# A change to a kernel

A Trainium2 kernel in raw Bass. Each change is traced through the code before it is run; then its result is given, and at the end why.

## The inputs

From the reference program:

~~~python
kernel_name = 'mk_gnn_resnorm_d1_gnn_r32_ce6c53'
~~~

The reference program's inputs, by name, type and shape:

~~~text
x: float32 [3125, 128]
src: int32 [53125]
dst: int32 [53125]
edge_attr_64: float32 [53125, 64]
L0_gnn_u: float32 [1, 4]
L0_gnn_W1: float32 [192, 128]
L0_gnn_b1: float32 [128]
L0_gnn_g1: float32 [128]
L0_gnn_be1: float32 [128]
L0_gnn_W2: float32 [256, 256]
L0_gnn_b2: float32 [256]
L0_gnn_g2: float32 [256]
L0_gnn_be2: float32 [256]
L0_gnn_Wl: float32 [256, 128]
L0_gnn_bl: float32 [128]
~~~

## The kernel

This version passes the check below. Parts that the changes do not touch are left out, as marked.

~~~python
from contextlib import ExitStack
import concourse.bass as bass
from concourse import mybir
F32 = mybir.dt.float32
BF16 = mybir.dt.bfloat16
I32 = mybir.dt.int32
ALU = mybir.AluOpType
ACT = mybir.ActivationFunctionType
AX_X = mybir.AxisListType.X
P = 128
EPS = 1e-5
TINY = 1e-20
TILES = 4
GROUP = TILES * P
U = 4
KEEP = 3
WIN = 64
BEYOND = 64
WIDE = 256
def gnn_kernel(nc, x, src, dst, ea, W1, b1, g1, be1, W2, b2, g2, be2, Wl, bl, out):
    N, F = x.shape
    E, FE = ea.shape
    H2 = W2.shape[1] // P
    NT = 25
    PN = N // NT
    NG = (E + GROUP - 1) // GROUP
    NI = NG // U
    assert F == P and FE * 2 == P and NT * PN == N and NG == NI * U and H2 == 2
    LAST = E - (NG - 1) * GROUP
    LP = LAST // TILES
    LR = LAST - LP * TILES
    PAD = N
    YROWS = 25 * P
    NB = (N + WIDE) // WIDE
    NAGG = NB * WIDE
    assert NAGG >= N + WIN and NI % 2 == 0
    CH = 4 * PN
    CHUNKS = [(c, min(CH, N - c)) for c in range(0, N, CH)]
    NC = len(CHUNKS)
    DVE_MEAN = 2
    DVE_RELU = 6
    BATCH = [(t, min(4, NT - t)) for t in range(0, NT, 4)]
    DVE_NORM = [int(3 <= b < len(BATCH) - 1) for b in range(len(BATCH))]
    POOL_Z = list(range(1, len(BATCH) - 1))
    XLOADS = [BATCH[0:1], BATCH[1:2], BATCH[2:4], BATCH[4:]]
    YSAVES = [BATCH[0:2], BATCH[2:4], BATCH[4:6], BATCH[6:]]
    ytab = nc.dram_tensor("ytab", (YROWS, F), F32, kind="Internal").ap()
    h2x_dram = nc.dram_tensor("h2x_dram", (NT, P, H2 * PN), F32, kind="Internal").ap()
    spill = nc.dram_tensor("spill", (NI, P, TILES * F), F32, kind="Internal").ap()
    rc_dram = nc.dram_tensor("rc_dram", (N,), F32, kind="Internal").ap()
    hot_dram = nc.dram_tensor("hot_dram", (NI, P, U * TILES * WIN), BF16, kind="Internal").ap()
    ctx = ExitStack()
    with ctx:
        def sb(name, shape, dt=F32):
            return ctx.enter_context(nc.sbuf_tensor(name, shape, dt))
        def pb(name, shape):
            return ctx.enter_context(nc.psum_tensor(name, shape, F32))
        def sem(name):
            return ctx.enter_context(nc.semaphore(name))
        GF = TILES * F
# ... lines 61 to 74 left out
        srci = sb("srci", [P, TILES, NG], I32)
# ... lines 76 to 88 left out
        RCN = NI // 2 - 5
        RCP = (N - 1) // RCN // 8 * 8
        XTP = NT // RCN
        NODEIN = 16 * ((H2 + 1) * (RCN + 1) + 3 + 3 * H2)
        TAB = 16 * (len(YSAVES) + 1)
        ghot = work2[:, :, :].rearrange("p q w -> p (q w)")
        wsum = srci[:, :, :].rearrange("p j g -> p (j g)").bitcast(F32)[:, 0:U * WIN].rearrange(
            "p (q w) -> p q w", q=U)
        giota = hotb[:, :, :].rearrange("p q w -> p (q w)").bitcast(F32)
        at = NI * KEEP * GF
        def tail(n):
            nonlocal at
            at -= n
            return res[:, at:at + n]
# ... lines 103 to 114 left out
        def head(n):
            nonlocal near
            near += n
            return res[:, near - n:near]
# ... lines 119 to 135 left out
        mv2 = head(2 * H2)
        assert H2 * N + NT * F + (H2 + H2 + 1) * P <= 9 * KEEP * GF and near <= (NI - 3) * KEEP * GF
        w2x = agg[:, 0:H2 * P]
        h2x = agg[:, H2 * P:H2 * P + H2 * PN]
        assert NT == NI - 1 and all((i + 1) * KEEP * GF <= NI * KEEP * GF - N + i * PN for i in range(NT))
        psT = [pb(f"psT{i}", [P, 512]) for i in range(2)]
        psH = [pb(f"psH{i}", [P, GF]) for i in range(2)]
        psC = [pb(f"psC{i}", [P, GF]) for i in range(2)]
        psS = pb("psS", [P, 512])
        psX = pb("psX", [P, 512])
        psA = [psH[0], psH[1], psC[0], psC[1]]
        negu = psX[:, 0:F].unsqueeze(1).broadcast_to([P, TILES, F])
        BANK = [psT[0], psT[1], psS] + psA
        s_x = [sem(f"x_loaded{k}") for k in range(len(XLOADS))]
# ... lines 150 to 157 left out
        s_dv = sem("dve_chain")
        s_rowf = sem("rows_as_float")
        s_rowt = sem("rows_turned")
        s_idx = sem("indices_ready")
        s_xps = sem("x_turned_psum")
        s_xt = sem("xt_ready")
        s_yps = sem("y_psum")
        s_ysb = sem("y_ready")
        s_zr = sem("zeros_ready")
        s_tab = sem("table_written")
        x_ps = sem("w2_x_psum")
        x_out = sem("w2_x_copied")
        x_saved = sem("w2_x_saved")
        ea_loaded = [sem(f"ea_loaded{i}") for i in range(2)]
        ea_turned = sem("ea_turned")
        eat_ready = sem("eat_ready")
        prod_ready = sem("ea_product_ready")
        gathered = [sem(f"gathered{i}") for i in range(U)]
        h_ready = sem("h_ready")
        sq_ready = sem("sq_ready")
        h_summed = sem("h_summed")
        sq_summed = sem("sq_summed")
        s_folded = sem("sums_folded")
        spilled = sem("spilled")
        hotb_ready = sem("hotb_ready")
        cnt_ps = sem("cnt_psum_ready")
        cnt_added = sem("cnt_added")
        s_set = sem("memory_preset")
        s_bn1 = sem("bn1_chain")
        s_sqrt1 = sem("bn1_sqrt")
        s_uin = sem("diag_u_ready")
        s_ups = sem("u_spread")
        reload = sem("group_back")
        slot_passed = sem("slot_passed")
        hot_saved = sem("hot_saved")
        hot_back = [sem(f"hot_back{i}") for i in range(2)]
        sums_over = sem("sums_over")
# ... lines 195 to 227 left out
        s_z = sem("z_ready")
# ... lines 229 to 240 left out
        def c(i, n=1):
            return col[:, i:i + n]
        def resg(i, q):
            return res[:, bass.ds((i * KEEP + q) * GF, GF)]
        def slot(i, q):
            return resg(i, q) if q < KEEP else away
        def sq_fold(k):
            return sq[:, 0, k * F:(k + 1) * F]
        def tiles(g):
            return g.rearrange("p (j f) -> p j f", j=TILES)
        def first(i, q, back_by):
            return isinstance(i, int) and U * i + q < back_by
        def normalise(act, b, zv, zov):
            t0, n = BATCH[b]
            act.wait_ge(s_ln, b + 1)
            for t in range(t0, t0 + n - DVE_NORM[b]):
                act.activation(zov[:, t, :], zv[:, t, :], ACT.Identity, bias=nm3[0:PN, t:t + 1],
                               scale=rs3[0:PN, t:t + 1]).then_inc(s_zo, 1)
        def counts_out(q):
            q.dma_start(cntc[0:PN, :], cnt[0:1, 0:N]).then_inc(s_cc, 16)
        def counts_to_dram(q):
            q.wait_ge(s_rc, 2)
            q.dma_start(rc_dram.rearrange("(p t) -> p t", t=NT), cntc[0:PN, :]).then_inc(s_rcd, 16)
        def counts_back(q, k):
            q.dma_start(cnt[:, bass.ds(k * RCP, RCP)], rc_dram[bass.ds(k * RCP, RCP)].partition_broadcast(P)
                        ).then_inc(s_rcb, 16)
        def last_counts_back(q):
            q.dma_start(cnt[:, RCN * RCP:N], rc_dram[RCN * RCP:N].partition_broadcast(P)).then_inc(s_rcb, 16)
        def invert_counts(dve):
            dve.wait_ge(s_cc, 16)
            dve.tensor_scalar(cntc[0:PN, :], cntc[0:PN, :], 1.0, None, ALU.max).then_inc(s_rc, 1)
            dve.wait_ge(s_rc, 1)
            dve.reciprocal(cntc[0:PN, :], cntc[0:PN, :]).then_inc(s_rc, 1)
        def general(dve, resg):
# ... lines 275 to 283 left out
            dve.tensor_tensor(loc[:, :, :], loc[:, :, :],
                              psT[0][:, 0:NG].unsqueeze(1).broadcast_to([P, TILES, NG]), ALU.add).then_inc(g_iota, 1)
            with dve.Fori(0, NI) as i:
                for q in range(U):
# ... lines 288 to 294 left out
                    with dve.Fori(0, NB) as b:
# ... lines 296 to 300 left out
                        dve.wait_ge(g_hot, NB * g + b + 1)
                        dve.tensor_scalar(now, now, float(WIDE), None, ALU.add).then_inc(g_iota, 1)
                        dve.wait_ge(g_summed, NB * g + b + 1)
                        a = agg[:, bass.ds(b * WIDE, WIDE)]
                        n = cnt[:, bass.ds(b * WIDE, WIDE)]
                        dve.tensor_tensor(a, a, psH[0][:, 0:WIDE], ALU.add)
                        dve.tensor_tensor(n, n, psH[1][:, 0:WIDE], ALU.add).then_inc(g_added, 1)
                        dve.wait_ge(g_added, NB * g + b + 1)
            none = res[:, NI * KEEP * GF - NAGG:NI * KEEP * GF]
# ... lines 310 to 319 left out
        def _(sp):
            def load_lists():
                sp.wait_ge(s_rowset, 1)
                for r, d in ((srow, src), (drow, dst)):
                    sp.dma_start(r[0:NG - 1, :].bitcast(I32),
                                  d[0:(NG - 1) * GROUP].rearrange("(g e) -> g e", e=GROUP)).then_inc(s_rows, 16)
                    sp.dma_start(r[NG - 1:NG, 0:LAST].bitcast(I32),
                                  d[(NG - 1) * GROUP:E].rearrange("(g e) -> g e", g=1)).then_inc(s_rows, 16)
# ... lines 328 to 350 left out
            def load_ea(i, q):
                if not first(i, q, 2):
                    sp.wait_ge(ea_turned, U * i + q - 1)
                s = ea_loaded[q % 2]
                sp.dma_start(ear[:, q % 2, :],
                             ea[bass.ds((i * U + q) * GROUP, GROUP), :].rearrange(
                                 "(p j) f -> p (j f)", j=TILES)).then_inc(s, 16)
# ... lines 358 to 381 left out
            sp.dma_start(ear[LP + 1:P, 1, :],
                         zr[n1:n1 + n2].rearrange("(p f) -> p f", f=TILES * FE)).then_inc(s, 16)
            sp.wait_ge(spilled, 16 * NI)
            sp.wait_ge(hot_saved, 16 * NI)
            sp.wait_ge(s_folded, 3)
            wide = sp.value_load(rowi[0:1, 0:1], min_val=0, max_val=N)
            def load_hot(i, par):
                sp.dma_start((hotb, hotb2)[par][:, :, :].rearrange("p q w -> p (q w)"),
                             hot_dram[bass.ds(i, 1), :, :].rearrange("a p w -> (a p) w")
                             ).then_inc(hot_back[par], 16)
            def load_back(i):
                sp.wait_ge(m_ready, U * i + 1)
                sp.sem_inc(slot_passed, 1)
                sp.wait_ge(reload, 16 * (i + 1))
                sp.sem_inc(slot_passed, 1)
                sp.dma_start(resg(i, 0), spill[bass.ds(i + 1, 1), :, :].rearrange("a p f -> (a p) f")
                             ).then_inc(reload, 16)
            h2v = h2.rearrange("p (h t c) -> p h t c", h=H2, t=NT)
            xnv2 = xn[0:PN, :].rearrange("p (t f) -> p t f", t=NT)
            def load_nodes(k, half):
                for h in range(H2 if half == 0 else 0):
                    sp.dma_start(h2v[:, h, bass.ds(k * XTP, XTP), :],
                                 h2x_dram[bass.ds(k * XTP, XTP), :, h * PN:(h + 1) * PN].rearrange("t p c -> p t c")
                                 ).then_inc(s_nodein, 16)
                if half == 1:
                    sp.dma_start(xnv2[:, bass.ds(k * XTP, XTP), :],
                                 x[bass.ds(k * XTP * PN, XTP * PN), :].rearrange("(t p) f -> p t f", p=PN)
                                 ).then_inc(s_nodein, 16)
                    counts_back(sp, k)
            def load_rest():
                last_counts_back(sp)
                for h in range(H2):
                    sp.dma_start(h2v[:, h, RCN * XTP:NT, :],
                                 h2x_dram[RCN * XTP:NT, :, h * PN:(h + 1) * PN].rearrange("t p c -> p t c")
                                 ).then_inc(s_nodein, 16)
                sp.dma_start(xnv2[:, RCN * XTP:NT, :],
                             x[RCN * XTP * PN:N, :].rearrange("(t p) f -> p t f", p=PN)).then_inc(s_nodein, 16)
            def load_weights():
                sp.dma_start(w2, W2[F:2 * F, :]).then_inc(s_nodein, 16)
                sp.dma_start(wl.rearrange("p (k c) -> p k c", k=H2), Wl.rearrange("(k p) c -> p k c", k=H2)
                             ).then_inc(s_nodein, 16)
                sp.dma_start(blr[0:PN, :], bl.partition_broadcast(PN)).then_inc(s_nodein, 16)
            with sp.If(wide < WIN):
                load_hot(0, 0)
                sp.dma_start(back, spill[0, :, :]).then_inc(reload, 16)
# ... lines 427 to 430 left out
                def load_step(i, par):
                    sp.wait_ge(hotf_ready, U * (i - 1))
                    sp.sem_inc(slot_passed, 1)
                    load_hot(i, par)
                    load_back(i - 1)
# ... lines 436 to 438 left out
                sp.wait_ge(s_rcd, 16)
                with sp.Fori(2, 5) as k:
                    for par in range(2):
                        load_step(2 * k + par, par)
                load_weights()
                with sp.Fori(5, NI // 2) as k:
                    for par in range(2):
                        load_step(2 * k + par, par)
                        load_nodes(k - 5, par)
                load_rest()
            with sp.Else():
                sp.dma_start(back, spill[0, :, :]).then_inc(g_back, 16)
                with sp.Fori(1, NI) as i:
                    sp.wait_ge(g_m, U * i)
                    sp.sem_inc(slot_passed, 1)
                    sp.dma_start(back, spill[bass.ds(i, 1), :, :].rearrange("a p f -> (a p) f")
                                 ).then_inc(g_back, 16)
                sp.wait_ge(g_m, NG)
# ... lines 457 to 459 left out
                sp.wait_ge(s_rcd, 16)
                with sp.Fori(0, RCN) as k:
                    for half in range(2):
                        load_nodes(k, half)
# ... lines 464 to 475 left out
        def _(pool):
            pool.memset(srow.bitcast(I32), PAD)
            pool.memset(drow.bitcast(I32), PAD).then_inc(s_rowset, 1)
            pool.memset(ident[:, :], 0.0).then_inc(s_pool, 1)
            pool.wait_ge(s_pool, 1)
            pool.affine_select(out=ident[:, :], in_=ident[:, :], compare_op=ALU.not_equal, fill=1.0, base=0,
                               pattern=[[-1, P]], channel_multiplier=1).then_inc(s_ident, 1)
            pool.memset(zeros, 0.0).then_inc(s_zr, 1)
            pool.iota(iota[:, :], [[1, WIN]], base=0, channel_multiplier=0,
                      allow_small_or_imprecise_dtypes=True)
            pool.memset(onesb[:, :], 1.0)
            pool.memset(ones[:, :], 1.0)
            pool.memset(epsc[:, :], EPS)
            pool.memset(cnt[:, :], 0.0)
            pool.drain().then_inc(s_set, 1)
            pool.wait_ge(s_tab, TAB)
            pool.wait_ge(s_idx, 1)
            def gather(i, q):
                g = U * i + q
                if g >= U:
                    pool.wait_ge(h_ready, g - U + 1)
                if q == KEEP and i:
                    pool.wait_ge(spilled, 16 * i)
                    pool.wait_ge(sq_ready, g - U + 1)
                    pool.wait_ge(h_summed, g - U + 1)
                if i == NI - 1 and q == 0:
                    pool.wait_ge(x_ps, NT)
                rows = res[:, (i * KEEP + q) * GF:(i * KEEP + q + 1) * GF] if q < KEEP else away
                for j in range(TILES):
                    pool.indirect_dma_start(
                        rows[:, j * F:(j + 1) * F], None, ytab,
                        bass.IndirectOffsetOnAxis(ap=srci[:, j, g:g + 1], axis=0)
                    ).then_inc(gathered[q], 16)
            for i in range(NI):
                for q in range(U):
                    gather(i, q)
            def add_window(i, q):
                g = U * i + q
                base = nc.values_load(basei[0:1, bass.ds(g, 1)], engines=(mybir.EngineType.Pool,), min_val=0,
                                      max_val=N, skip_runtime_bounds_check_because="dst holds node numbers")
                pool.wait_ge(wsum_ready, g + 1)
                if not first(i, q, 1):
                    pool.wait_ge(agg_added, g)
                w = agg[:, bass.ds(base, WIN)]
                pool.tensor_tensor(w, w, wsum[:, q, :], ALU.add).then_inc(agg_added, 1)
            wide = pool.value_load(rowi[0:1, 0:1], min_val=0, max_val=N)
            pool.wait_ge(agg_set, 2)
            pool.tensor_scalar(agg[:, :], agg[:, :], c(C_U), -1.0, ALU.mult, ALU.mult).then_inc(agg_set, 1)
            pool.wait_ge(agg_set, 3)
            with pool.If(wide < WIN):
                for i in range(2):
                    for q in range(U):
                        add_window(i, q)
                with pool.Fori(1, NI // 2) as k:
                    for i in (2 * k, 2 * k + 1):
                        for q in range(U):
# ... lines 532 to 541 left out
            for t in range(NT):
                rows = xn[0:PN, t * F:(t + 1) * F]
                last = pool.tensor_tensor(rows, rows, blr[0:PN, :], ALU.add)
            last.then_inc(s_bl, 1)
            pool.wait_ge(s_bl, 2)
            for b in POOL_Z:
                t0, n = BATCH[b]
                zb = z[0:PN, t0 * F:(t0 + n) * F]
                pool.wait_ge(s_relu, b + 1)
                pool.tensor_tensor(zb, zb, xn[0:PN, t0 * F:(t0 + n) * F], ALU.add).then_inc(s_z, 1)
        @block.tensor
        def _(pe):
            pe.wait_ge(s_ident, 1)
            def turn_lists():
                pe.wait_ge(s_rowf, 2)
                for k, r in enumerate((srowf, drowf)):
                    rv = r[0:NG, :].rearrange("g (p j) -> g j p", j=TILES)
                    for j in range(TILES):
                        last = pe.transpose((psS, psX)[k][:, j * NG:(j + 1) * NG], rv[:, j, :], ident[0:NG, 0:NG])
                    last.then_inc(s_rowt, 1)
                pe.transpose(psT[0][0:1, 0:NG], rowst[0:NG, 0:1], ident[0:NG, 0:NG])
                pe.transpose(psT[1][0:1, 0:NG], rowst[0:NG, 2:3], ident[0:NG, 0:NG]).then_inc(s_rowt, 1)
            xv = xn0[0:PN, :].rearrange("p (t f) -> p t f", t=NT)
            xtv = xt0.rearrange("f (p t) -> f t p", t=NT)
            def turn_x(b):
                t0, n = BATCH[b]
                pe.wait_ge(s_x[next(k for k, part in enumerate(XLOADS) if BATCH[b] in part)], 16)
                if b >= 2:
                    pe.wait_ge(s_xt, b - 1)
                for t in range(n):
                    last = pe.transpose(psC[b % 2][:, t * PN:(t + 1) * PN], xv[:, t0 + t, :], ident[0:PN, 0:PN])
                last.then_inc(s_xps, 1)
            LISTS = len(BATCH) - 1
            turn_x(0)
            for b, (t0, n) in enumerate(BATCH):
                if b + 1 < len(BATCH):
                    turn_x(b + 1)
                pe.wait_ge(s_xt, b + 1)
                if b == 0:
                    pe.wait_ge(s_wsgn, 1)
                if b == LISTS:
                    turn_lists()
                if b >= 2:
                    pe.wait_ge(s_ysb, b - 1)
                for t in range(n):
                    last = pe.matmul(psH[b % 2][0:PN, t * F:(t + 1) * F], xtv[:, t0 + t, :], w1x[:, :],
                                     start=True, stop=True)
                last.then_inc(s_yps, 1)
            pe.wait_ge(s_idx, 1)
            pe.wait_ge(s_set, 1)
            pe.wait_ge(s_wsgn, 2)
            def product(i, q):
                g = U * i + q
                pe.wait_ge(ea_loaded[q % 2], 16 * (2 * i + q // 2 + 1) if not (isinstance(i, int) and g == NG - 1)
                           else 16 * (2 * i + q // 2 + 4))
                if not first(i, q, 2):
                    pe.wait_ge(eat_ready, g - 1)
                for b in range(2):
                    last = pe.transpose(psT[q % 2][:, b * P:(b + 1) * P], ear[:, q % 2, b * P:(b + 1) * P], ident[:, :])
                last.then_inc(ea_turned, 1)
                pe.wait_ge(eat_ready, g + 1)
                if not first(i, q, 2):
                    pe.wait_ge(h_ready, g - 1)
                for b in range(2):
                    last = pe.matmul(psH[q % 2][:, b * 2 * F:(b + 1) * 2 * F], eat[:, q % 2, b * P:(b + 1) * P],
                                     w1e[:, :, :].rearrange("p a f -> p (a f)"), start=True, stop=True)
                last.then_inc(prod_ready, 1)
            def counts(i, q):
                g = U * i + q
                pe.wait_ge(hotb_ready, g + 1)
                if not first(i, q, 2):
                    pe.wait_ge(cnt_added, g - 1)
                for j in range(TILES):
                    last = pe.matmul(psC[q % 2][:, 0:WIN], onesb[:, :], hotb[:, q, j * WIN:(j + 1) * WIN],
                                     start=(j == 0), stop=(j == TILES - 1))
                last.then_inc(cnt_ps, 1)
            def x_product(i):
                pe.wait_ge(cnt_added, U * i + 1)
                for h in range(H2):
                    last = pe.matmul(psC[0][:, h * PN:(h + 1) * PN], w2x[:, h * P:(h + 1) * P],
                                     xt0[:, bass.ds(i * PN, PN)], start=True, stop=True)
                last.then_inc(x_ps, 1)
            def edge_step(i):
                turned_out = not (isinstance(i, int) and i == NI - 1)
                for q in range(U):
                    product(i, q)
                    if q == 2 and turned_out:
                        pe.wait_ge(x_out, i + 1)
                    counts(i, q)
                    if q == 1 and turned_out:
                        x_product(i)
            edge_step(0)
            with pe.Fori(1, NI - 1) as i:
                edge_step(i)
            edge_step(NI - 1)
            for k in range(2):
                pe.wait_ge(s_folded, k + 1)
                last = pe.matmul(psT[0][:, k:k + 1], sq_fold(k), ones[:, :], start=True, stop=True)
            last.then_inc(s_folded, 1)
            pe.wait_ge(s_uin, 1)
            pe.matmul(psX[:, 0:F], work[:, 3, F:2 * F], work[:, 3, 0:F], start=True, stop=True).then_inc(s_ups, 1)
            wide = pe.value_load(rowi[0:1, 0:1], min_val=0, max_val=N)
            def window_sum(i, q):
                g = U * i + q
                pe.wait_ge(m_ready, g + 1)
                pe.wait_ge(hotf_ready, g + 1)
                if not first(i, q, 4):
                    pe.wait_ge(wsum_ready, g - 3)
                for j in range(TILES):
                    n = min(WIN + BEYOND, (TILES - j) * WIN)
                    last = pe.matmul(psA[q][:, 0:n], mx[:, q, j * F:(j + 1) * F], hotf[:, q, j * WIN:j * WIN + n],
                                     start=(j == 0), stop=(j == TILES - 1))
                last.then_inc(summed, 1)
            pe.wait_ge(cnt_added, NG)
            with pe.If(wide < WIN):
                for q in range(U):
                    window_sum(0, q)
                with pe.Fori(1, NI) as i:
                    for q in range(U):
                        window_sum(i, q)
            with pe.Else():
                pe.wait_ge(g_base, 1)
                pe.matmul(psT[0][:, 0:NG], work[0:1, 3, F:2 * F], work[0:1, 2, 0:NG], start=True,
                          stop=True).then_inc(g_base, 1)
                with pe.Fori(0, NG) as g:
                    with pe.Fori(0, NB) as b:
                        pe.wait_ge(g_m, g + 1)
                        pe.wait_ge(g_hot, NB * g + b + 1)
                        for j in range(TILES):
                            pe.matmul(psH[0][:, 0:WIDE], mx[:, 0, j * F:(j + 1) * F], ghot[:, j * WIDE:(j + 1) * WIDE],
                                      start=(j == 0), stop=(j == TILES - 1))
                        for j in range(TILES):
                            last = pe.matmul(psH[1][:, 0:WIDE], work[:, 3, F:2 * F],
                                             ghot[:, j * WIDE:(j + 1) * WIDE], start=(j == 0), stop=(j == TILES - 1))
                        last.then_inc(g_summed, 1)
            pe.wait_ge(s_w2s, 1)
            for h in range(H2):
                last = pe.matmul(psX[:, 2 * F + h:2 * F + h + 1], w2[:, h * P:(h + 1) * P], c(C_U), start=True,
                                 stop=True)
            last.then_inc(s_w2s, 1)
# ... lines 682 to 700 left out
                    for h in range(H2):
                        n0 = h * N + (t0 + t) * PN
                        last = pe.matmul(o, h2r[:, n0:n0 + PN], wl[:, h * F:(h + 1) * F], start=(h == 0),
                                         stop=(h == H2 - 1))
                last.then_inc(s_ops, 1)
        @block.scalar
        def _(act):
            act.dma_start(w1x[:, :], W1[0:F, :]).then_inc(s_w1x, 16)
            act.dma_start(gbc, g1.partition_broadcast(P)).then_inc(s_w1x, 16)
            for b, (t, n) in enumerate(BATCH):
                act.wait_ge(s_yps, b + 1)
                act.activation(ysb[0:PN, t * F:(t + n) * F], psH[b % 2][0:PN, 0:n * F], ACT.Copy).then_inc(s_ysb, 1)
            def turned(i, q):
                g = U * i + q
                act.wait_ge(ea_turned, g + 1)
                if not first(i, q, 2):
                    act.wait_ge(prod_ready, g - 1)
                act.activation(eat[:, q % 2, :], psT[q % 2][:, 0:2 * P], ACT.Copy).then_inc(eat_ready, 1)
            def squares(i, q):
                g = U * i + q
                act.wait_ge(h_ready, g + 1)
                if q == KEEP:
                    act.dma_start(spill[bass.ds(i, 1), :, :].rearrange("a p f -> (a p) f"), away).then_inc(spilled, 16)
                elif q == KEEP - 1:
                    act.wait_ge(hotb_ready, U * i + U)
                    act.dma_start(hot_dram[bass.ds(i, 1), :, :].rearrange("a p w -> (a p) w"),
                                  hotb[:, :, :].rearrange("p q w -> p (q w)")).then_inc(hot_saved, 16)
                if not first(i, q, 2):
                    act.wait_ge(sq_summed, g - 1)
                act.activation(sq[:, q % 2, :], slot(i, q), ACT.Square).then_inc(sq_ready, 1)
            def x_product_out(i):
                act.wait_ge(x_ps, i + 1)
                if not (isinstance(i, int) and i == 0):
                    act.wait_ge(x_saved, 16 * i)
                act.activation(h2x, psC[0][:, 0:H2 * PN], ACT.Copy).then_inc(x_out, 1)
                act.wait_ge(x_out, i + 1)
                act.dma_start(h2x_dram[bass.ds(i, 1), :, :].rearrange("a p c -> (a p) c"), h2x).then_inc(x_saved, 16)
            def edge_step(i):
                for q in range(U):
                    if q < U - 1:
                        turned(i, q + 1)
                    elif not (isinstance(i, int) and i == NI - 1):
                        turned(i + 1, 0)
                    squares(i, q)
                    if q == 1 and not (isinstance(i, int) and i == NI - 1):
                        x_product_out(i)
            act.wait_ge(s_idx, 1)
            turned(0, 0)
            edge_step(0)
            act.wait_ge(s_tab, TAB)
            with act.Fori(1, NI - 1) as i:
                edge_step(i)
            edge_step(NI - 1)
            act.wait_ge(s_bn1, 4)
            act.activation(c(C_SD), c(C_V), ACT.Sqrt).then_inc(s_sqrt1, 1)
            wide = act.value_load(rowi[0:1, 0:1], min_val=0, max_val=N)
            def hot_rows(i, q, par, uses):
                g = U * i + q
                if q == 0:
                    act.wait_ge(hot_back[par], 16 * uses)
                if not first(i, q, 4):
                    act.wait_ge(summed, g - 3)
                act.activation(hotf[:, q, :], (hotb, hotb2)[par][:, q, :], ACT.Copy).then_inc(hotf_ready, 1)
            def window_out(i, q):
                g = U * i + q
                act.wait_ge(summed, g + 1)
                if not first(i, q, 4):
                    act.wait_ge(agg_added, g - 3)
                act.activation(wsum[:, q, :], psA[q][:, 0:WIN], ACT.Copy).then_inc(wsum_ready, 1)
            def spread_step(i, par, uses):
                for q in range(U):
                    hot_rows(i, q, par, uses)
                    if q >= 2:
                        window_out(i, q - 2)
                    elif not (isinstance(i, int) and i == 0):
                        window_out(i - 1, q + 2)
            act.wait_ge(prod_ready, NG)
            with act.If(wide < WIN):
                for par in range(2):
                    spread_step(par, par, 1)
                with act.Fori(1, NI // 2) as k:
                    for par in range(2):
                        spread_step(2 * k + par, par, k + 1)
# ... lines 784 to 800 left out
            def relu(n):
                c0, cw = CHUNKS[n]
                for h in range(H2 if n >= DVE_RELU else 1):
                    act.activation(h2r[:, h * N + c0:h * N + c0 + cw], h2[:, h * N + c0:h * N + c0 + cw], ACT.Relu,
                                   bias=colh[:, 12 + h:13 + h], scale=colh[:, 10 + h:11 + h]).then_inc(s_h2r, 1)
# ... lines 806 to 815 left out
        def _(dve):
            chain = [0]
            def link(ins):
                chain[0] += 1
                ins.then_inc(s_dv, 1)
                dve.wait_ge(s_dv, chain[0])
            dve.memset(w1e[:, :, :], 0.0).then_inc(s_w, 1)
            dve.wait_ge(s_w1x, 32)
            link(dve.tensor_scalar(sgn, gbc, 0.0, 2.0, ALU.is_ge, ALU.mult))
            link(dve.tensor_scalar(sgn, sgn, -1.0, None, ALU.add))
            dve.tensor_tensor(w1x[:, :], w1x[:, :], sgn, ALU.mult).then_inc(s_wsgn, 1)
            xtv = xt0.rearrange("f (p t) -> f t p", t=NT)
            def turned_x(b):
                t0, n = BATCH[b]
                dve.wait_ge(s_xps, b + 1)
                dve.tensor_copy(xtv[:, t0:t0 + n, :], psC[b % 2][:, 0:n * PN].rearrange("f (t p) -> f t p", t=n)
                                ).then_inc(s_xt, 1)
# ... lines 833 to 835 left out
            dve.tensor_copy(srowf[0:NG, :], srow[0:NG, :].bitcast(I32))
            link(dve.tensor_copy(drowf[0:NG, :], drow[0:NG, :].bitcast(I32)))
            turned_x(2)
            dve.tensor_reduce(rowst[0:NG, 0:1], drowf[0:NG, :], AX_X, ALU.min)
            turned_x(3)
            link(dve.tensor_reduce(rowst[0:NG, 1:2], drowf[0:NG, :], AX_X, ALU.max))
            turned_x(4)
            dve.tensor_scalar(drowf[0:NG, :], drowf[0:NG, :], rowst[0:NG, 0:1], None, ALU.subtract).then_inc(s_rowf, 1)
# ... lines 844 to 846 left out
            dve.wait_ge(s_rowt, 3)
            link(dve.tensor_copy(srci[:, :, :].rearrange("p j g -> p (j g)"), psS[:, 0:TILES * NG]))
            dve.wait_ge(s_cols, 16 * 6)
            for a in range(2):
                last = dve.tensor_tensor(w1e[:, a, :], w1e[:, a, :], sgn, ALU.mult)
            last.then_inc(s_wsgn, 1)
            dve.tensor_copy(loc[:, :, :].rearrange("p j g -> p (j g)"), psX[:, 0:TILES * NG])
            link(dve.tensor_reduce(rowc[0:1, 0:1], psT[1][0:1, 0:NG], AX_X, ALU.max))
            dve.tensor_copy(rowi[0:1, 0:1], rowc[0:1, 0:1])
            link(dve.tensor_copy(basei[0:1, :], psT[0][0:1, 0:NG]))
            dve.memset(col[:, C_M:C_M + 1], 0.0).then_inc(s_idx, 1)
            def onehot_b(i, q):
                g = U * i + q
                if not first(i, q, 4):
                    dve.wait_ge(cnt_ps, g - 3)
                    dve.wait_ge(hot_saved, 16 * i)
                dve.tensor_tensor(hotb[:, q, :].rearrange("p (j w) -> p j w", j=TILES),
                                  iota[:, :].unsqueeze(1).broadcast_to([P, TILES, WIN]),
                                  loc[:, :, bass.ds(g, 1)].broadcast_to([P, TILES, WIN]), ALU.is_equal).then_inc(hotb_ready, 1)
            def add_counts(i, q):
                g = U * i + q
                base = dve.value_load(basei[0:1, bass.ds(g, 1)], min_val=0, max_val=N)
                dve.wait_ge(cnt_ps, g + 1)
                if not first(i, q, 1):
                    dve.wait_ge(cnt_added, g)
                w = cnt[:, bass.ds(base, WIN)]
                dve.tensor_tensor(w, w, psC[q % 2][:, 0:WIN], ALU.add).then_inc(cnt_added, 1)
            def make_h(i, q):
                g = U * i + q
                dve.wait_ge(prod_ready, g + 1)
                dve.wait_ge(gathered[q], 64 * (i + 1))
                dve.tensor_tensor(slot(i, q), psH[q % 2][:, :], slot(i, q), ALU.add).then_inc(h_ready, 1)
            def sum_h(i, q):
                g = U * i + q
                dve.wait_ge(h_ready, g + 1)
                if not first(i, q, 1):
                    dve.wait_ge(h_summed, g)
                dve.tensor_tensor(psS[:, :], slot(i, q), psS[:, :], ALU.add).then_inc(h_summed, 1)
            def sum_sq(i, q):
                g = U * i + q
                dve.wait_ge(sq_ready, g + 1)
                if not first(i, q, 1):
                    dve.wait_ge(sq_summed, g)
                dve.tensor_tensor(psX[:, :], sq[:, q % 2, :], psX[:, :], ALU.add).then_inc(sq_summed, 1)
            def fold(k, ps):
                dve.tensor_reduce(sq_fold(k), ps[:, :].rearrange("p (j f) -> p f j", j=TILES), AX_X, ALU.add
                                  ).then_inc(s_folded, 1)
            def edge_step(i):
                for q in range(U):
                    make_h(i, q)
                    if q < U - 1:
                        onehot_b(i, q + 1)
                    elif not (isinstance(i, int) and i == NI - 1):
                        onehot_b(i + 1, 0)
                    sum_h(i, q)
                    add_counts(i, q)
                    if isinstance(i, int) and U * i + q == NG - 1:
                        dve.wait_ge(h_summed, NG)
                        dve.wait_ge(sq_summed, NG - 1)
                        fold(0, psS)
                    sum_sq(i, q)
            dve.wait_ge(s_set, 1)
            dve.wait_ge(s_idx, 1)
            link(dve.tensor_scalar(c(C_AG), c(C_G), 0.0, 2.0, ALU.is_ge, ALU.mult))
            link(dve.tensor_scalar(c(C_AG), c(C_AG), -1.0, None, ALU.add))
            link(dve.tensor_tensor(c(C_B1), c(C_B1), c(C_AG), ALU.mult))
            link(dve.tensor_tensor(c(C_AG), c(C_G), c(C_AG), ALU.mult))
            link(dve.tensor_scalar(c(C_AG), c(C_AG), TINY, None, ALU.max))
            link(dve.reciprocal(c(C_T), c(C_AG)))
            link(dve.tensor_tensor(c(C_T), c(C_T), c(C_BE), ALU.mult))
            onehot_b(0, 0)
            dve.memset(psS[:, :], 0.0)
            dve.memset(psX[:, :], 0.0)
            edge_step(0)
            with dve.Fori(1, NI - 1) as i:
                edge_step(i)
            edge_step(NI - 1)
            def mark_edgeless(half):
                if half == 0:
                    dve.wait_ge(x_saved, 16 * NT)
                cut = slice(half * NAGG // 2, (half + 1) * NAGG // 2)
                dve.tensor_scalar(agg[:, cut], cnt[:, cut], 0.0, None, ALU.is_equal).then_inc(agg_set, 1)
            dve.wait_ge(cnt_added, NG)
            dve.wait_ge(sq_summed, NG)
            fold(1, psX)
            mark_edgeless(0)
            def bn(ins):
                bnc[0] += 1
                ins.then_inc(s_bn1, 1)
                dve.wait_ge(s_bn1, bnc[0])
            bnc = [0]
# ... lines 938 to 940 left out
            bn(dve.tensor_tensor(c(C_V), c(C_Q), c(C_V), ALU.subtract))
            bn(dve.tensor_scalar(c(C_V), c(C_V), 0.0, EPS, ALU.max, ALU.add))
            bn(dve.tensor_tensor(c(C_M), c(C_M), c(C_B1), ALU.add))
            bn(dve.tensor_tensor(c(C_M), c(C_B1), c(C_M), ALU.subtract))
            dve.wait_ge(s_sqrt1, 1)
            bn(dve.scalar_tensor_tensor(out=c(C_U), in0=c(C_T), scalar=c(C_SD), in1=c(C_M), op0=ALU.mult,
                                        op1=ALU.add))
            dve.wait_ge(spilled, 16 * NI)
            dve.tensor_scalar(work[:, 3, 0:F], ident[:, :], c(C_U), -1.0, ALU.mult, ALU.mult)
            dve.memset(work[:, 3, F:2 * F], 1.0).then_inc(s_uin, 1)
# ... lines 951 to 954 left out
            def maxes(i, q):
                g = U * i + q
                if not first(i, q, 4):
                    dve.wait_ge(summed, g - 3)
                if q < KEEP:
                    hin = resg(i, q)
                else:
                    dve.wait_ge(reload, 16 * (i + 1))
                    hin = back if isinstance(i, int) and i == 0 else resg(i - 1, 0)
                dve.tensor_tensor(tiles(mx[:, q, :]), tiles(hin), negu, ALU.max).then_inc(m_ready, 1)
            def sum_step(i):
                for q in range(U):
                    maxes(i, q)
            wide = dve.value_load(rowi[0:1, 0:1], min_val=0, max_val=N)
            with dve.If(wide < WIN):
                sum_step(0)
                sum_step(1)
                invert_counts(dve)
                with dve.Fori(2, NI) as i:
                    sum_step(i)
            with dve.Else():
                general(dve, resg)
            dve.wait_ge(s_nodein, NODEIN)
# ... lines 978 to 984 left out
            for n, (c0, cw) in enumerate(CHUNKS):
                for h in range(H2):
                    k = H2 * n + h
                    dve.wait_ge(s_h2ps, k + 1)
                    hc = h2[:, h * N + c0:h * N + c0 + cw]
                    dve.tensor_tensor(hc, BANK[k % len(BANK)][:, 0:cw], hc, ALU.add).then_inc(s_h2, 1)
                dve.wait_ge(s_h2, H2 * n + 1)
                dve.bn_stats(bsv[:, n, :], h2[:, c0:c0 + cw]).then_inc(s_h2st, 1)
            dve.wait_ge(s_w2s, 2)
            dve.tensor_tensor(k2[:, 4:6], k2[:, 4:6], psX[:, 2 * F:2 * F + H2], ALU.add)
            dve.wait_ge(s_h2st, NC)
            dve.bn_aggr(mv2[:, 0:2], bs2)
            dve.wait_ge(s_sm2, 2 * NC)
            link(dve.tensor_reduce(mv2[:, 2:4], sm2.rearrange("p (k n) -> p k n", k=2), AX_X, ALU.add))
            link(dve.tensor_scalar(mv2[:, 2:4], mv2[:, 2:4], 1.0 / N, None, ALU.mult))
            link(dve.tensor_tensor(colh[:, 6:7], mv2[:, 2:3], mv2[:, 2:3], ALU.mult))
            bn2 = [0]
            def b2n(ins):
                bn2[0] += 1
                ins.then_inc(s_bn2, 1)
                dve.wait_ge(s_bn2, bn2[0])
            mvv = mv2.rearrange("p (h k) -> p h k", k=2)
            b2n(dve.tensor_tensor(mv2[:, 3:4], mv2[:, 3:4], colh[:, 6:7], ALU.subtract))
            b2n(dve.tensor_scalar(colh[:, 6:8], mvv[:, :, 1], 0.0, EPS, ALU.max, ALU.add))
            b2n(dve.tensor_tensor(colh[:, 14:16], mvv[:, :, 0], k2[:, 4:6], ALU.add))
            link(dve.tensor_tensor(colh[:, 14:16], k2[:, 4:6], colh[:, 14:16], ALU.subtract))
# ... lines 1011 to 1034 left out
            def out_max(b):
                t0, n = BATCH[b]
                dve.wait_ge(s_ops, b + 1)
                dve.tensor_tensor(zv[:, t0:t0 + n, :],
                                  BANK[b % 4][0:PN, 0:n * F].rearrange("p (t f) -> p t f", t=n),
                                  nbl[0:PN, :].unsqueeze(1).broadcast_to([PN, n, F]), ALU.max).then_inc(s_relu, 1)
                if b not in POOL_Z:
                    zb = z[0:PN, t0 * F:(t0 + n) * F]
                    dve.wait_ge(s_relu, b + 1)
                    dve.tensor_tensor(zb, zb, xn[0:PN, t0 * F:(t0 + n) * F], ALU.add).then_inc(s_zd, 1)
            def row_stats(b):
                t0, n = BATCH[b]
                if b in POOL_Z:
                    dve.wait_ge(s_z, POOL_Z.index(b) + 1)
                else:
                    dve.wait_ge(s_zd, b + 1 - sum(k < b for k in POOL_Z))
                for t in range(t0, t0 + n):
                    ins = dve.bn_stats(b3[:, t, :], zv[:, t, :])
                ins.then_inc(s_rst, 1)
            def join_stats(b):
                t0, n = BATCH[b]
                dve.wait_ge(s_rst, b + 1)
                for t in range(t0, t0 + n):
                    ins = dve.bn_aggr(m3[:, t, :], b3[:, t, :])
                ins.then_inc(s_rag, 1)
            def rstd(b):
                t0, n = BATCH[b]
                dve.wait_ge(s_sqrt3, b + 1)
                dve.reciprocal(rs3[0:PN, t0:t0 + n], rs3[0:PN, t0:t0 + n]).then_inc(s_rs, 1)
            def shift(b):
                t0, n = BATCH[b]
                dve.wait_ge(s_rs, b + 1)
                dve.scalar_tensor_tensor(out=nm3[0:PN, t0:t0 + n], in0=m3[:, t0:t0 + n, 0], scalar=-1.0,
                                         in1=rs3[0:PN, t0:t0 + n], op0=ALU.mult, op1=ALU.mult).then_inc(s_ln, 1)
            zov = zo[0:PN, :].rearrange("p (t f) -> p t f", t=NT)
            def norm_last(b):
                t = sum(BATCH[b]) - 1
                if DVE_NORM[b]:
                    dve.wait_ge(s_ln, b + 1)
                    dve.tensor_scalar(zov[:, t, :], zv[:, t, :], rs3[0:PN, t:t + 1], nm3[0:PN, t:t + 1], ALU.mult,
                                      ALU.add).then_inc(s_zod, 1)
            dve.wait_ge(s_bl, 2)
            NBT = len(BATCH)
# ... lines 1078 to 1085 left out
_INS = ['x', 'src', 'dst', 'edge_attr_64', 'L0_gnn_W1', 'L0_gnn_b1', 'L0_gnn_g1', 'L0_gnn_be1', 'L0_gnn_W2',
        'L0_gnn_b2', 'L0_gnn_g2', 'L0_gnn_be2', 'L0_gnn_Wl', 'L0_gnn_bl']
def kernel(**inputs):
# ... lines 1089 to 1093 left out
    for name in _INS:
        a = np.ascontiguousarray(inputs[name])
        arrays[f"in_{name}"] = a
        args.append(nc.dram_tensor(f"in_{name}", a.shape, mybir.dt.from_np(a.dtype), kind="ExternalInput").ap())
    shape = inputs['x'].shape
    args.append(nc.dram_tensor("out_dram", shape, F32, kind="ExternalOutput").ap())
# ... lines 1100 to 1103 left out
~~~

## The check

Each version is built for the chip and then run in the instruction-level simulator with its race detector on. The run must end, and the outputs must be finite and agree with the reference within bounds. A version can fail by a data race, a semaphore race, a deadlock, NaN or inf, wrong values, a read of memory that it has not written, or a refusal by the build. The simulator fills memory that was never written with NaN and refuses most reads of bytes that still belong to an earlier tile.

## Change 1, to the kernel above

~~~diff
--- before.py
+++ after.py
@@ -173,7 +173,7 @@
         eat_ready = sem("eat_ready")
         prod_ready = sem("ea_product_ready")
         gathered = [sem(f"gathered{i}") for i in range(U)]
-        h_ready = sem("h_ready")
+        z_ready = sem("z_ready_in_slot")
         sq_ready = sem("sq_ready")
         h_summed = sem("h_summed")
         sq_summed = sem("sq_summed")
@@ -493,18 +493,13 @@
             def gather(i, q):
                 g = U * i + q
                 if g >= U:
-                    pool.wait_ge(h_ready, g - U + 1)
-                if q == KEEP and i:
-                    pool.wait_ge(spilled, 16 * i)
-                    pool.wait_ge(sq_ready, g - U + 1)
                     pool.wait_ge(h_summed, g - U + 1)
-                if i == NI - 1 and q == 0:
-                    pool.wait_ge(x_ps, NT)
+                pool.wait_ge(z_ready, g + 1)
                 rows = res[:, (i * KEEP + q) * GF:(i * KEEP + q + 1) * GF] if q < KEEP else away
                 for j in range(TILES):
                     pool.indirect_dma_start(
                         rows[:, j * F:(j + 1) * F], None, ytab,
-                        bass.IndirectOffsetOnAxis(ap=srci[:, j, g:g + 1], axis=0)
+                        bass.IndirectOffsetOnAxis(ap=srci[:, j, g:g + 1], axis=0), compute_op=ALU.add
                     ).then_inc(gathered[q], 16)
             for i in range(NI):
                 for q in range(U):
@@ -601,7 +596,7 @@
                 last.then_inc(ea_turned, 1)
                 pe.wait_ge(eat_ready, g + 1)
                 if not first(i, q, 2):
-                    pe.wait_ge(h_ready, g - 1)
+                    pe.wait_ge(z_ready, g - 1)
                 for b in range(2):
                     last = pe.matmul(psH[q % 2][:, b * 2 * F:(b + 1) * 2 * F], eat[:, q % 2, b * P:(b + 1) * P],
                                      w1e[:, :, :].rearrange("p a f -> p (a f)"), start=True, stop=True)
@@ -716,9 +711,19 @@
                 if not first(i, q, 2):
                     act.wait_ge(prod_ready, g - 1)
                 act.activation(eat[:, q % 2, :], psT[q % 2][:, 0:2 * P], ACT.Copy).then_inc(eat_ready, 1)
+            def part(i, q):
+                g = U * i + q
+                act.wait_ge(prod_ready, g + 1)
+                if q == KEEP and not (isinstance(i, int) and i == 0):
+                    act.wait_ge(spilled, 16 * i)
+                    act.wait_ge(sq_ready, g - U + 1)
+                    act.wait_ge(h_summed, g - U + 1)
+                if isinstance(i, int) and i == NI - 1 and q == 0:
+                    act.wait_ge(x_ps, NT)
+                act.activation(slot(i, q), psH[q % 2][:, :], ACT.Copy).then_inc(z_ready, 1)
             def squares(i, q):
                 g = U * i + q
-                act.wait_ge(h_ready, g + 1)
+                act.wait_ge(gathered[q], 64 * (i + 1))
                 if q == KEEP:
                     act.dma_start(spill[bass.ds(i, 1), :, :].rearrange("a p f -> (a p) f"), away).then_inc(spilled, 16)
                 elif q == KEEP - 1:
@@ -736,16 +741,24 @@
                 act.wait_ge(x_out, i + 1)
                 act.dma_start(h2x_dram[bass.ds(i, 1), :, :].rearrange("a p c -> (a p) c"), h2x).then_inc(x_saved, 16)
             def edge_step(i):
+                over = isinstance(i, int) and i == NI - 1
                 for q in range(U):
-                    if q < U - 1:
-                        turned(i, q + 1)
-                    elif not (isinstance(i, int) and i == NI - 1):
-                        turned(i + 1, 0)
+                    if q + 3 < U:
+                        turned(i, q + 3)
+                    elif not over:
+                        turned(i + 1, q + 3 - U)
+                    if q + 2 < U:
+                        part(i, q + 2)
+                    elif not over:
+                        part(i + 1, q + 2 - U)
                     squares(i, q)
                     if q == 1 and not (isinstance(i, int) and i == NI - 1):
                         x_product_out(i)
             act.wait_ge(s_idx, 1)
-            turned(0, 0)
+            for q in range(3):
+                turned(0, q)
+                if q < 2:
+                    part(0, q)
             edge_step(0)
             act.wait_ge(s_tab, TAB)
             with act.Fori(1, NI - 1) as i:
@@ -871,14 +884,9 @@
                     dve.wait_ge(cnt_added, g)
                 w = cnt[:, bass.ds(base, WIN)]
                 dve.tensor_tensor(w, w, psC[q % 2][:, 0:WIN], ALU.add).then_inc(cnt_added, 1)
-            def make_h(i, q):
-                g = U * i + q
-                dve.wait_ge(prod_ready, g + 1)
+            def sum_h(i, q):
+                g = U * i + q
                 dve.wait_ge(gathered[q], 64 * (i + 1))
-                dve.tensor_tensor(slot(i, q), psH[q % 2][:, :], slot(i, q), ALU.add).then_inc(h_ready, 1)
-            def sum_h(i, q):
-                g = U * i + q
-                dve.wait_ge(h_ready, g + 1)
                 if not first(i, q, 1):
                     dve.wait_ge(h_summed, g)
                 dve.tensor_tensor(psS[:, :], slot(i, q), psS[:, :], ALU.add).then_inc(h_summed, 1)
@@ -893,13 +901,12 @@
                                   ).then_inc(s_folded, 1)
             def edge_step(i):
                 for q in range(U):
-                    make_h(i, q)
                     if q < U - 1:
                         onehot_b(i, q + 1)
                     elif not (isinstance(i, int) and i == NI - 1):
                         onehot_b(i + 1, 0)
+                    add_counts(i, q)
                     sum_h(i, q)
-                    add_counts(i, q)
                     if isinstance(i, int) and U * i + q == NG - 1:
                         dve.wait_ge(h_summed, NG)
                         dve.wait_ge(sq_summed, NG - 1)
~~~

### Trace

1. The diff in order.
   - Semaphore `h_ready` becomes `z_ready`.
   - Pool `gather`: drops the waits on `h_ready`, `spilled`, `sq_ready` and `x_ps`. It now waits `h_summed >= g - U + 1` and `z_ready >= g + 1`, and the gather into `res`/`away` gets `compute_op=ALU.add`.
   - PE `product`: the guard on `psH[q % 2]` becomes `z_ready >= g - 1`.
   - ACT: new `part` copies `psH[q % 2]` into `slot(i, q)`. It carries the waits on `spilled`, `sq_ready`, `h_summed` and `x_ps`.
   - ACT `squares`: waits `gathered[q]` instead of `h_ready`.
   - ACT `edge_step`: issues `turned` three groups ahead and `part` two groups ahead. The prologue is `turned(0,0)`, `part(0,0)`, `turned(0,1)`, `part(0,1)`, `turned(0,2)`.
   - DVE: `make_h` is gone, `sum_h` waits `gathered[q]`, and `add_counts` moves before `sum_h`.

2. Is the accumulating gather legal? It is issued from `pool`, and the Trainium skill's DMA page ties accumulation during DMA to the GpSimd path. Source `ytab` and destination `res` are both F32, so no cast is involved. The four DMAs of one group write disjoint columns `j*F:(j+1)*F`. The destination is written by `part`, and `z_ready >= g + 1` puts that write before the accumulate. No fault is found in the operand.

3. Does the PSUM reuse hold? For g = 2, `psH[0]` was read by `part(0,0)`, which raises `z_ready` to 1. PE waits `z_ready >= 1` before the matmuls of product(0,2). The DVE reader of `psH` is removed, so `part` is the only edge-step reader left. That guard suffices.

4. Are slots kept until all readers finish? For q < KEEP each group has its own columns of `res`. For `away` at g = 7, `part(1,3)` waits `spilled >= 16`, `sq_ready >= 4` and `h_summed >= 4`. These cover the spill DMA, the square and the sum of g = 3. The reuse of `away` closes. Whether early table buffers share low columns of `res` with `part(0,0)`, which runs before ACT's `wait_ge(s_tab, TAB)`, depends on omitted allocations; it is left open.

5. ACT order for the first trip. Prologue: `turned(0,0)` needs `ea_turned >= 1`; `part(0,0)` needs `prod_ready >= 1`; `turned(0,1)` needs `ea_turned >= 2`; `part(0,1)` needs `prod_ready >= 2`; `turned(0,2)` needs `ea_turned >= 3` and `prod_ready >= 1`. Then `edge_step(0)`, q = 0: `q + 3 < U` is 3 < 4, so `turned(0,3)` comes first, then `part(0,2)`, then `squares(0,0)`. At q = 1: `turned(1,0)`, `part(0,3)`, `squares(0,1)`, and only then `x_product_out(0)`.

6. PE order for the first trip: product(0,0), counts(0,0), product(0,1), counts(0,1), `x_product(0)`, product(0,2), `pe.wait_ge(x_out, 1)`, counts(0,2), product(0,3). The `x_out` wait follows from `if q == 2 and turned_out`, with `turned_out` true at i = 0. It protects `psC[0]`, and the diff does not touch it.

7. Can PE reach that wait? counts(0,0) needs `hotb_ready >= 1`, given by DVE's `onehot_b(0, 0)` before its step. counts(0,1) needs 2, given by `onehot_b(0,1)` as DVE's first instruction in q = 0. `x_product(0)` needs `cnt_added >= 1`: DVE's `add_counts(0,0)` now runs right after `onehot_b(0,1)` and waits only `cnt_ps >= 1`. Product(0,2) needs its load, which waits `ea_turned >= 1`, then `eat_ready >= 1` for the transpose. It raises `ea_turned` to 3, needs `eat_ready >= 3` from ACT's `turned(0,2)`, and needs `z_ready >= 1`. All are available, so PE arrives at `x_out >= 1`.

8. Can ACT pass `turned(0,3)`? It starts with `act.wait_ge(ea_turned, g + 1)`, that is `ea_turned >= 4`. The only printed increment is `last.then_inc(ea_turned, 1)` in `product`, one per group, so the fourth comes from product(0,3). In PE's stream that stands behind `pe.wait_ge(x_out, 1)`.
   The only printed increment of `x_out` is the Copy in `x_product_out`, whose first use in ACT's stream stands after `turned(0,3)`, `turned(1,0)` and `squares(0,1)`. The overview page of the Trainium skill gives each engine its own instruction stream, joined only through semaphores, so neither engine can skip its wait. PE waits for `x_out` 1 at 0, and ACT waits for `ea_turned` 4 at 3. The cycle is closed.

9. Could the earlier code have had this cycle? There ACT ran `turned(0,1)`, `squares(0,0)`, `turned(0,2)`, `squares(0,1)`, `x_product_out(0)`, and only then `turned(0,3)` at q = 2. `x_out` was raised before `ea_turned` 4 was needed. The lookahead of three is what moves the wait across it.

10. The other engines stop too. DVE finishes `sum_h(0,0)` after the gather of g = 0, then blocks in `sum_sq(0,0)` on `sq_ready >= 1`, because `squares(0,0)` is behind `turned(0,3)`. Pool issues g = 0 and g = 1, then waits `z_ready >= 3`, which `part(0,2)` would give. Neither can raise `x_out` or `ea_turned`.

11. A middle trip would meet the same pattern: `turned(i,3)` is issued at q = 0 before `x_product_out(i)`, while product(i,3) waits behind `x_out >= i + 1`. It is never reached.

12. Weighing: the hang in group 0 is certain on every schedule and needs no timing. The overlap question of step 4 rests on omitted lines and is only possible. The forecast is a deadlock between ACT's wait on `ea_turned` and PE's wait on `x_out`.

Verdict before the run: it deadlocks (chance of passing: 2 in 100).

### Result

The version failed with a data race.

~~~text
RaceCondition: Single-core race (core 0)
READ(psS) without proper synchronization with prior op WRITE(psS) which is DVE instruction #34, but this READ is only synchronized with DVE instructions through #33.
Prior Instruction I-3296 : DVE Memset out=[dt.float32@psS_set:[[512, 128], [1, 512]]] mode=Const constant=0 
Current Instruction I-3315 : DVE TensorTensor wait:S[gathered0]>=64 out=[dt.float32@psS_set:[[512, 128], [1, 512]]] in=[dt.float32@res_set:[[39936, 128], [1, 512]], dt.float32@psS_set:[[512, 128], [1, 512]]] op=AluOpType.add  update:S[h_summed]++1
~~~

## Trying a fix

The message: `sum_h(0,0)` reads `psS` after `gathered0 >= 64`, while DVE is known complete only through #33, one short of the `psS` memset, #34. The deleted `make_h` raised `h_ready` behind both memsets, and `sum_h` waited on it; `gathered[0]` comes from Pool and proves nothing of them. `psX` has the same slip. Linking the second memset makes DVE wait for both. Step 8's hang is also real. Moving `x_product_out` alone would not cure it: `turned(0,3)` needs product(0,3), behind counts(0,2), behind `onehot_b(0,2)`, behind `sum_sq(0,0)`, behind `squares(0,0)`, which follows `turned(0,3)`. So in this try `turned` leads by two, and `x_product_out(i)` precedes `turned(i,3)`. `part` keeps its lead of two.

~~~diff
--- before.py
+++ after.py
@@ -744,8 +744,10 @@
                 over = isinstance(i, int) and i == NI - 1
                 for q in range(U):
-                    if q + 3 < U:
-                        turned(i, q + 3)
+                    if q == 1 and not over:
+                        x_product_out(i)
+                    if q + 2 < U:
+                        turned(i, q + 2)
                     elif not over:
-                        turned(i + 1, q + 3 - U)
+                        turned(i + 1, q + 2 - U)
                     if q + 2 < U:
                         part(i, q + 2)
@@ -753,11 +755,8 @@
                         part(i + 1, q + 2 - U)
                     squares(i, q)
-                    if q == 1 and not (isinstance(i, int) and i == NI - 1):
-                        x_product_out(i)
             act.wait_ge(s_idx, 1)
-            for q in range(3):
+            for q in range(2):
                 turned(0, q)
-                if q < 2:
-                    part(0, q)
+                part(0, q)
             edge_step(0)
             act.wait_ge(s_tab, TAB)
@@ -924,5 +923,5 @@
             onehot_b(0, 0)
             dve.memset(psS[:, :], 0.0)
-            dve.memset(psX[:, :], 0.0)
+            link(dve.memset(psX[:, :], 0.0))
             edge_step(0)
             with dve.Fori(1, NI - 1) as i:
~~~

The link's wait covers both memsets. `turned(i,2)` needs only `onehot_b(i,1)` and `add_counts(i,0)`, both before DVE's gather wait; `turned(i,3)` follows `x_out`. Loop calls `part(i + 1, 0)` skip the integer-only `x_ps` wait, but `x_product_out(i)` has already waited for that count. The early `part` writes precede ACT's table wait, and omitted aliases of `res` are the main remaining risk. Passing is likelier than not. Chance of passing: 77 in 100.

The patched version passed the check.

The run confirms that the patched version passes in the simulator; it was not run on a chip. The link cures the `psS` race by a real completion wait. The `turned` hunks, tested only together with it, give up that copy's third group of lead; `part` and the accumulating gather stay. The forecast's "needs only" is false: `turned(i,2)` also waits `prod_ready`. The try's "`psX` has the same slip" is false too: `sum_sq(0,0)` waits `sq_ready` 1 from `squares(0,0)`, which follows `part(0,2)` and its wait for `prod_ready` 3. PE raises that count only after its wait for `hotb_ready` 2, and `onehot_b(0,1)`, which raises it, is issued on DVE after both memsets. No other printed place needs mending.

## Why change 1 failed

The deciding rule is the checker's: program order on DVE does not synchronise a read after a write. Before the change, `make_h`'s completion, issued after the memsets, stood for them.

The Trainium skill agrees that DRAIN alone does not make it safe, but in its measured cases one intervening DVE op removed the stale read. Here three stand between (`psX` memset, `onehot_b(0, 1)`, `add_counts`), so a chip would likely be unharmed (not run).

The trace in hindsight. Step 10 passed over the fault: "DVE finishes `sum_h(0,0)`". It took for granted that the read of `psS` was ordered after its memset. No step asked which earlier DVE writes the wait on `h_ready` had covered, though step 1 recorded that `make_h` was gone.

The cycle of step 8 survives a recount, but no run shows it, since the race ended the run first. Step 8 stopped at the `x_out` wait and did not follow counts(0,2) back through DVE, where a second cycle closes without `x_out`.

Step 12's forecast was false because the race was not among the faults it weighed: by step 10's own account `sum_h(0,0)` executes before everything stops, so a race there is met earlier. The patched version has neither cycle: `turned` leads by two, and `x_product_out(i)` comes before `turned(i,3)`.

To carry over. When a change removes or replaces a wait, check which earlier writes of the signalling engine, such as an accumulator memset, that wait also covered, and whether another wait still covers them. Rank a race on an instruction that executes before a deadlock ahead of that deadlock.
